# A change to a kernel

A Trainium2 kernel in raw Bass. Each change is traced through the code before it is run; then its result is given, and at the end why.

## The inputs

The reference program's inputs, by name, type and shape:

~~~text
x: float32 [8, 128, 128]
ctx_1024: float32 [8, 128, 128]
mask_BxSxS2_ik1: int32 [8, 128, 128]
L0_attn_w_q: float32 [16, 64, 128]
L0_attn_w_k: float32 [16, 64, 128]
L0_attn_w_v: float32 [16, 64, 128]
L0_attn_w_o: float32 [128, 1024]
L0_xattn_Wq: float32 [128, 128]
L0_xattn_bq: float32 [128]
L0_xattn_Wk: float32 [128, 128]
L0_xattn_bk: float32 [128]
L0_xattn_Wv: float32 [128, 128]
L0_xattn_bv: float32 [128]
L0_xattn_Wo: float32 [128, 128]
L0_xattn_bo: float32 [128]
L0_ffn_router_w: float32 [8, 128]
L0_ffn_w_gate: float32 [8, 256, 128]
L0_ffn_w_up: float32 [8, 256, 128]
L0_ffn_w_down: float32 [8, 128, 256]
~~~

## The kernel

This version passes the check below. Parts that the changes do not touch are left out, as marked.

~~~python
from contextlib import ExitStack
import concourse.bass as bass
from concourse import mybir
F32 = mybir.dt.float32
F32R = mybir.dt.float32r
BF16 = mybir.dt.bfloat16
I32 = mybir.dt.int32
ALU = mybir.AluOpType
ACT = mybir.ActivationFunctionType
AX_X = mybir.AxisListType.X
P = 128
EPS = 1e-5
# ... lines 13 to 16 left out
def spread(ap, axis, count):
    wide = ap.unsqueeze(axis)
    shape = list(wide.shape)
    shape[axis] = count
    return wide.broadcast_to(shape)
def build_decoder(nc, x, xT, ctxT, mask, wqT, wkT, wvT, woT, cwqT, cwkT, cwvT, cwoT, cbq, cbk, cbv, cbo,
                  parts, routerT, gateT, upT, down, out):
    B, S, D = x.shape
    H, DQ = 16, 64
    HC, DC = 16, 8
    E = routerT.shape[1]
    F = gateT.shape[1] // E
    NG = H // 4
    FB = F // P
    KB = E * FB
    CH = 256
    NCH = B * S // CH
    TB = CH // P
# ... lines 35 to 41 stand in the diff
    assert (S, D, H * DQ, HC * DC) == (P, P, 1024, D)
    with ExitStack() as ctx:
        def sb(name, shape, dt=F32):
            return ctx.enter_context(nc.sbuf_tensor(name, shape, dt))
        def sem(name):
            return ctx.enter_context(nc.semaphore(name))
        x_tok = sb("x_tok", [P, B, D])
        xT_all = sb("xT_all", [P, (B + 2) * S])
        ctxT_all = sb("ctxT_all", [P, (B + 2) * S])
        mask_add = sb("mask_add", [P, B, S], BF16)
        raw = sb("raw", [P, 2 * E * F])
        w_raw = raw[:, 0:3 * H * DQ].rearrange("p (a c) -> p a c", a=3)
# ... lines 54 to 59 left out
        cwq_sb = sb("cwq_sb", [P, 4, P])
# ... lines 61 to 63 left out
        cbq_sb = sb("cbq_sb", [P, 4])
# ... lines 65 to 67 left out
        gu_hi = sb("gu_hi", [P, 2, E * F], F32R)
        gu_lo = sb("gu_lo", [P, 2, E * F], F32R)
        down_sb = sb("down_sb", [P, KB, D])
# ... lines 71 to 75 left out
        qkT = sb("qkT", [P, 2, H // 2, 2 * S])
        v_sb = sb("v_sb", [P, H, DQ + 1])
        nmax_s = sb("nmax_s", [P, H])
        masked_s = sb("masked_s", [P, 2, 4, S])
        probs_s = sb("probs_s", [P, 2, 4, S])
        probsT_s = sb("probsT_s", [P, 2, 4, S])
# ... lines 82 to 87 left out
        x1 = sb("x1", [P, D])
# ... lines 89 to 92 left out
        x1T = sb("x1T", [P, S])
# ... lines 94 to 97 left out
        q_f = sb("q_f", [P, 4, S])
# ... lines 99 to 105 left out
        probs_c = sb("probs_c", [P, 2, 4, S])
        probsT_c = sb("probsT_c", [P, 2, 4, S])
        rsum_c = sb("rsum_c", [P, HC])
        ccat = sb("ccat", [P, HC, DC])
        ccatT = sb("ccatT", [P, S])
        res2 = sb("res2", [P, D])
        stat2 = sb("stat2", [P, 6])
        mv2 = sb("mv2", [P, 4])
        x2_cur = sb("x2_cur", [P, D])
        x2T_cur = sb("x2T_cur", [P, S])
        x2_all = sb("x2_all", [P, B, D])
        x2T_hi = sb("x2T_hi", [P, B * S], F32R)
        x2T_lo = sb("x2T_lo", [P, B * S], F32R)
        logits = sb("logits", [P, B, E])
        r_m = sb("r_m", [P, 4, B])
        r_a = sb("r_a", [P, 6, B, E])
# ... lines 122 to 131 stand in the diff
        keep1, keep2, hot1, hot2, s2 = [
            free_s[:, 2 * TB * D + i * B * E:2 * TB * D + (i + 1) * B * E].rearrange("p (b e) -> p b e", b=B)
            for i in range(5)]
        stat3 = sb("stat3", [P, TB, 6])
        mv3 = sb("mv3", [P, TB, 4])
        bank = [ctx.enter_context(nc.psum_tensor(f"bank{i}", [P, 512], F32)) for i in range(8)]
# ... lines 138 to 148 stand in the diff
        stored = sem("stored")
        consts = sem("consts")
        mask_set = sem("mask_set")
# ... lines 152 to 154 left out
        gu_split = sem("gu_split")
# ... lines 156 to 160 left out
        maxed = {k: sem(f"maxed_{k}") for k in "sc"}
        exped = {k: sem(f"exped_{k}") for k in "sc"}
        turned = {k: sem(f"turned_{k}") for k in "sc"}
        turned_evac = {k: sem(f"turned_evac_{k}") for k in "sc"}
# ... lines 165 to 167 left out
             "ctx_ready ctx_copied mask_ready ck_proj cv_proj ck_evac cv_evac x1T_ps x1T_evac cq_proj cq_evac k_hi_done "
             "q_hi_done x1bo_done stack_k stack_q rec_c ccat_norm").split()]
        (ccatT_ps, ccatT_evac, wo_c, res2_done, stat2_done, aggr2_done, var2_done, pow2_done, x2_ready, x2T_ps,
# ... lines 171 to 180 stand in the diff
        def wait_apart(eng, *waits):
            waits = [(s, v if isinstance(v, int) else eng.snap(eng.to_reg(v), min_val=0)) for s, v in waits]
            eng.wait_ge(consts, 2)
            for s, v in waits:
                wait(eng, s, v)
        def slots(eng, slot):
            slot(0, 0, True, False, False)
            slot(1, 1, True, True, False)
            with eng.Fori(1, B // 2) as pair:
                slot(pair * 2, 0, True, True, True)
                slot(pair * 2 + 1, 1, True, True, True)
            slot(B, 0, False, True, True)
# ... lines 193 to 195 left out
        def _(sp):
# ... lines 197 to 206 left out
            sp.dma_start(cbrow[:, 0, :], cbv.rearrange("(a d) -> a d", a=1).broadcast_to([P, D])).then_inc(ld_cw, 16)
            sp.dma_start(cbrow[:, 1, :], cbo.rearrange("(a d) -> a d", a=1).broadcast_to([P, D])).then_inc(ld_cw, 16)
# ... lines 209 to 213 left out
            sp.dma_start(down_sb[:], down).then_inc(ld_down, 16)
# ... lines 215 to 221 left out
        def _(pool):
# ... lines 223 to 239 left out
            for e in range(E):
                last = pool.memset(pos[:, :, e:e + 1], float(e - E))
# ... lines 242 to 257 left out
            def slot(n, odd, do_self, do_cross, do_post):
# ... lines 259 to 266 left out
                if do_self:
                    pool.wait_ge(ld_gu, 32)
                    raw = gu_raw[:, :, bass.ds(n * WP, WP)]
# ... lines 270 to 279 left out
                if do_post:
                    wait_apart(pool, (x2_ready, l + 1))
# ... lines 282 to 284 left out
                    pool.tensor_copy(hi, x2T_cur[:]).then_inc(x2_split, 1)
                    wait_apart(pool, (x2_split, 2 * l + 1))
                    pool.tensor_tensor(lo, x2T_cur[:], hi.bitcast(F32), ALU.subtract).then_inc(x2_split, 1)
                if do_self:
                    wait_apart(pool, (maxed["c"], NG * n), (mask_set, 1))
# ... lines 290 to 294 left out
            for c in range(NCH):
                for tb in range(TB):
                    pool.wait_ge(var3_done, c * TB + tb + 1)
# ... lines 298 to 300 left out
        def _(act):
            act.dma_start(w_raw[:, 1, :], wkT).then_inc(ld_wk, 16)
            act.dma_start(ctxT_all[:, 0:B * S], ctxT).then_inc(ld_ctx, 16)
            act.dma_start(xT_all[:, 2 * S:B * S], xT[:, 2 * S:B * S]).then_inc(ld_xT_rest, 16)
            act.dma_start(mask_all, mask.rearrange("b q t -> q b t")).then_inc(ld_mask, 16)
            act.dma_start(x_tok[:], x.rearrange("b q d -> q b d")).then_inc(ld_x, 16)
            for i, cols in W_PARTS:
                act.wait_ge((ld_wq, ld_wk, ld_wv)[i], 16)
                act.activation(w_hi[:, i, cols], w_raw[:, i, cols], ACT.Copy, scale=W_SCALE[i]).then_inc(w_hi_done, 1)
            def exp(kind, g, n):
                masked, probs, nmax = (masked_s, probs_s, nmax_s) if kind == "s" else (masked_c, probs_c, nmax_c)
                act.wait_ge(maxed[kind], NG * n + g + 1)
                wait(act, turned[kind], NG * n + g - 1)
                for i in range(4):
# ... lines 315 to 320 stand in the diff
                    act.wait_ge(qk_proj, 4 * n + p + 1)
                    act.copy(qkT[:, :, p, :], (SA, SB_)[p % 2][:].rearrange("p (a c) -> p a c", a=2)).then_inc(qk_evac, 1)
                def evac_x1T():
                    act.wait_ge(x1T_ps, m + 1)
                    act.copy(x1T[:], TB_[:, 0:S]).then_inc(x1T_evac, 1)
                def round_q():
                    if do_cross:
                        act.wait_ge(cq_evac, m + 1)
                        wait(act, stack_q, m)
                        act.activation(q_hi[:], q_f[:], ACT.Copy, scale=part[:, 0:1]).then_inc(q_hi_done, 1)
# ... lines 331 to 337 stand in the diff
                        exp(*order[i])
                first = isinstance(n, int) and n == 0
                def evac_k(a):
                    wait(act, stack_k, n)
# ... lines 342 to 344 left out
                    for c in range(2):
                        s = 2 * a + c
                        last = act.activation(k_f[:, s, :], k_banks(first)[a][:, c * 2 * S:(c + 1) * 2 * S], ACT.Identity,
                                              bias=cb[:, 1, s:s + 1])
                    last.then_inc(ck_evac, 1)
                def round_k():
                    act.wait_ge(ck_evac, n + 2)
                    act.activation(k_hi[:], k_f[:], ACT.Copy, scale=part[:, 1:2]).then_inc(k_hi_done, 2)
                if do_self and not odd:
# ... lines 354 to 361 left out
                    if do_cross:
                        evac_x1T()
                    for p in range(4, 7):
                        evac_qk(p)
# ... lines 366 to 378 stand in the diff
                        act.wait_ge(ones_set, 1)
                    evac_v(0, OS)
                    at(1)
                    if odd:
                        round_q()
                    evac_v(1, TC)
# ... lines 385 to 387 left out
                if do_self and not odd:
                    round_k()
                for i in range(len(order) + 1):
                    if 2 <= i < len(order):
                        at(i)
                    if i and order[i - 1][0] == "c" and do_cross:
                        g = order[i - 1][1]
# ... lines 395 to 414 stand in the diff
            dve.memset(cv[:], 1.0).then_inc(ones_set, 1)
            dve.wait_ge(ones_set, 1)
            for done, (i, cols) in enumerate(W_PARTS):
                dve.wait_ge(w_hi_done, done + 1)
# ... lines 419 to 425 stand in the diff
                    waits.append((mask_ready, n + 1))
# ... lines 427 to 442 stand in the diff
                r = rsum_s[:, 4 * g:4 * g + 4]
                dve.reciprocal(r, o[:, :, DQ]).then_inc(rec_s, 1)
                dve.wait_ge(rec_s, NG * n + g + 1)
                dve.tensor_tensor(cat[:, g], o[:, :, 0:DQ], spread(r, 2, DQ),
                                  ALU.mult).then_inc(cat_norm, 1)
            def evac_catT(a, n):
                dve.wait_ge(catT_ps, 2 * n + a + 1)
                dve.tensor_copy(catT[:, 4 * a:4 * a + 4, :].rearrange("p c t -> p (c t)"), TC[:]).then_inc(catT_evac, 1)
            def statistics(res, stat, mv, sems, n):
                res_done, stat_done, aggr_done, var_done = sems
                dve.wait_ge(res_done, n + 1)
                dve.bn_stats(stat, res).then_inc(stat_done, 1)
                wait_apart(dve, (stat_done, n + 1))
# ... lines 456 to 468 stand in the diff
                    dve.scalar_tensor_tensor(out=q_stack[:], in0=q_f[:], scalar=part[:, 2:3], in1=q_hi[:].bitcast(F32),
                                             op0=ALU.mult, op1=ALU.add).then_inc(stack_q, 1)
                if odd:
                    at(0, group_max)
# ... lines 473 to 478 stand in the diff
                    dve.wait_ge(wo_c, l + 1)
# ... lines 480 to 490 stand in the diff
                    dve.wait_ge(ld_cw, 160)
                    wait(dve, mixed["c"], NG * m)
                    for a in range(2):
                        last = dve.tensor_tensor(cv[:, a * HC:(a + 1) * HC, 0:DC],
# ... lines 495 to 505 stand in the diff
                    if i == AT_X2 - 1 and do_post:
                        dve.wait_ge(pow2_done, l + 1)
                        dve.tensor_scalar(x2_cur[:], res2[:], mv2[:, 0:1], mv2[:, 3:4], ALU.subtract,
                                          ALU.mult).then_inc(x2_ready, 1)
                    if i >= 1 and order[i - 1][0] == "s" and do_self:
                        normalise_s(order[i - 1][1], n)
                    if i in AT_CAT and do_self:
                        evac_catT(AT_CAT.index(i), n)
                    if i == AT_LOGITS and do_post:
# ... lines 515 to 520 stand in the diff
                    dve.scalar_tensor_tensor(out=k_stack[:], in0=k_f[:], scalar=part[:, 3:4], in1=k_hi[:].bitcast(F32),
                                             op0=ALU.mult, op1=ALU.add).then_inc(stack_k, 2)
                if do_self:
                    dve.wait_ge(wo_s, n + 1)
                    dve.wait_ge(ld_x, 16)
                    dve.tensor_tensor(res1[:], OS[:, 0:D], x_tok[:, bass.ds(n, 1), :].rearrange("p a d -> p (a d)"),
                                      ALU.add).then_inc(res1_done, 1)
                    statistics(res1[:], stat1[:], mv1, (res1_done, stat1_done, aggr1_done, var1_done), n)
                if do_cross:
                    o = OC[:, 0:HC * (DC + 1)].rearrange("p (h v) -> p h v", h=HC)
                    dve.wait_ge(mixed["c"], NG * m + NG)
                    dve.reciprocal(rsum_c[:], o[:, :, DC]).then_inc(rec_c, 1)
                    dve.wait_ge(rec_c, m + 1)
                    dve.tensor_tensor(ccat[:], o[:, :, 0:DC], spread(rsum_c[:], 2, DC),
                                      ALU.mult).then_inc(ccat_norm, 1)
                if do_self:
                    dve.wait_ge(pow1_done, n + 1)
                    wait(dve, x1T_ps, n)
                    wait(dve, x1bo_done, n)
                    dve.tensor_scalar(x1[:], res1[:], mv1[:, 0:1], mv1[:, 3:4], ALU.subtract,
                                      ALU.mult).then_inc(x1_ready, 1)
            slots(dve, slot)
            steps = [0]
# ... lines 544 to 549 stand in the diff
            d1, d2, t, u, e1, e2 = (r_a[:, i] for i in range(6))
            def wide(v):
                return spread(v, 2, E)
            tt = dve.tensor_tensor
            dve.wait_ge(logit_evac, B)
            def one_hot(dst, scores, top):
                step(tt(dst, scores, wide(top), ALU.is_equal))
                step(tt(dst, dst, pos[:], ALU.mult))
                step(dve.tensor_reduce(i1, dst, AX_X, ALU.min))
                step(tt(dst, pos[:], wide(i1), ALU.is_equal))
            def far(dst, diff, top):
                step(dve.scalar_tensor_tensor(out=dst, in0=s, scalar=-1.0, in1=s, op0=ALU.mult, op1=ALU.max))
# ... lines 562 to 569 left out
            step(dve.tensor_reduce(z1, s2[:], AX_X, ALU.max))
            step(tt(d2, s, wide(z1), ALU.subtract))
            far(keep2[:], d2, z1)
            step(tt(d2, s2[:], wide(z1), ALU.subtract))
            dve.engine_nop().then_inc(r_exp_in, 1)
            one_hot(hot2[:], s2[:], z1)
            dve.wait_ge(r_exp, 1)
            step(tt(e1, e1, keep1[:], ALU.mult))
            step(tt(e2, e2, keep2[:], ALU.mult))
            step(dve.tensor_reduce(z1, e1, AX_X, ALU.add))
            step(dve.tensor_reduce(z2, e2, AX_X, ALU.add))
            step(dve.reciprocal(z1, z1))
# ... lines 582 to 603 stand in the diff
            def statistics_of_y(c, tb):
                b = c * TB + tb
                dve.wait_ge(combined, (c * E + E - 1) * TB + tb + 1)
                dve.bn_stats(stat3[:, tb, :], acc[:, tb, :]).then_inc(stat3_done, 1)
                dve.wait_ge(stat3_done, b + 1)
                dve.bn_aggr(mv3[:, tb, 0:2], stat3[:, tb, :]).then_inc(aggr3_done, 1)
                dve.wait_ge(aggr3_done, b + 1)
                dve.tensor_scalar(mv3[:, tb, 2:3], mv3[:, tb, 1:2], EPS, None, ALU.add).then_inc(var3_done, 1)
            def normalise_y(c, tb):
                b = c * TB + tb
                dve.wait_ge(pow3_done, b + 1)
                wait(dve, stored, 16 * TB * c)
# ... lines 616 to 633 stand in the diff
                (wh, wl), (xh, xl) = w, xs
# ... lines 635 to 645 stand in the diff
                    rows, toks = slice(64 * (h % 2), 64 * (h % 2) + 64), slice(half * S, (half + 1) * S)
# ... lines 647 to 654 stand in the diff
                rows = slice(32 * j, 32 * j + 32)
                for i in range(4):
# ... lines 657 to 665 stand in the diff
                last.then_inc(turned[kind], 1)
            def mix_s(g, n):
                pe.wait_ge(turned_evac["s"], NG * n + g + 1)
                if g == 0:
                    pe.wait_ge(v_evac, 2 * n + 2)
                else:
                    pe.wait_ge(cat_norm, NG * n + g)
                for i, h in enumerate(GROUPS[g]):
                    last = pe.matmul(OS[:, i * (DQ + 1):(i + 1) * (DQ + 1)], probsT_s[:, g % 2, i, :], v_sb[:, h, :],
                                     start=True, stop=True)
                last.then_inc(mixed["s"], 1)
            def mix_c(j, m, half):
                pe.wait_ge(turned_evac["c"], NG * m + j + 1)
                for i in range(4):
                    h = 4 * j + i
                    last = pe.matmul(OC[:, h * (DC + 1):(h + WIDE) * (DC + 1)], probsT_c[:, j % 2, i, :],
                                     cv[:, half * HC + h:half * HC + h + WIDE, :].rearrange("p h v -> p (h v)"),
                                     start=True, stop=True)
                last.then_inc(mixed["c"], 1)
            def turn_cat(a, n):
                pe.wait_ge(cat_norm, NG * n + 2 * a + 2)
                for i in range(4):
                    g, half = 2 * a + i // 2, i % 2
                    last = pe.transpose(TC[:, i * P:(i + 1) * P],
                                        cat[:, g, 2 * half:2 * half + 2, :].rearrange("p h v -> p (h v)"), ident[:])
                last.then_inc(catT_ps, 1)
            def slot(n, odd, do_self, do_cross, do_post):
                m, l = n - 1, n - 2
                first = isinstance(n, int) and n == 0
                def project_qk(p):
# ... lines 696 to 704 left out
                    cols = slice(p * P, (p + 1) * P)
                    for a in range(2):
                        last = split_product(b[:, a * 2 * S:(a + 1) * 2 * S], (w_hi[:, a, cols], w_lo[:, a, cols]),
                                             (x_hi[:], x_lo[:]))
                    last.then_inc(qk_proj, 1)
                def project_v(c):
# ... lines 711 to 717 left out
                    cols, toks = slice(c * 512, (c + 1) * 512), slice(odd * S, (odd + 1) * S)
                    pe.matmul(b[:], x_hi[:, toks], w_hi[:, 2, cols], start=True, stop=False)
                    pe.matmul(b[:], x_hi[:, toks], w_lo[:, 2, cols], start=False, stop=False)
                    pe.matmul(b[:], x_lo[:, toks], w_hi[:, 2, cols], start=False, stop=True).then_inc(v_proj, 1)
                def turn_ccat():
                    pe.wait_ge(ccat_norm, l + 1)
                    pe.transpose(TB_[:, 0:S], ccat[:].rearrange("p h v -> p (h v)"), ident[:]).then_inc(ccatT_ps, 1)
                def project_out_c():
                    pe.wait_ge(ccatT_evac, l + 1)
                    pe.matmul(OC[:, 0:D], ccatT[:], cwo_sb[:], start=True, stop=True).then_inc(wo_c, 1)
                def turn_x1():
# ... lines 729 to 731 left out
                    pe.transpose(TB_[:, 0:S], x1[:], ident[:]).then_inc(x1T_ps, 1)
                def turn_x2():
                    pe.wait_ge(x2_ready, l + 1)
                    pe.transpose(OC[:, 0:S], x2_cur[:], ident[:]).then_inc(x2T_ps, 1)
                def project_kc(a):
# ... lines 737 to 740 left out
                    for c in range(2):
                        s = 2 * a + c
                        last = split_product(b[:, c * 2 * S:(c + 1) * 2 * S], (cwk_hi[:, s, :], cwk_lo[:, s, :]),
                                             (ctx_hi[:], ctx_lo[:]))
                    last.then_inc(ck_proj, 1)
                def project_vc():
                    pe.wait_ge(x1T_evac, m + 1)
                    pe.wait_ge(ctx_copied, m + 2)
                    for a in range(2):
                        last = pe.matmul(TB_[:, a * D:(a + 1) * D], ctx_cur[:, a * S:(a + 1) * S], cwv_sb[:], start=True,
                                         stop=True)
                    last.then_inc(cv_proj, 2)
                def project_qc():
                    pe.wait_ge(x1T_evac, m + 1)
# ... lines 755 to 771 stand in the diff
                        project_qk(1)
                        if not first:
# ... lines 774 to 793 stand in the diff
                        project_qk(7)
                    score(0)
                    score(1)
                    if do_self:
# ... lines 798 to 802 left out
                            pe.wait_ge(ck_evac, 2)
                else:
                    score(0)
# ... lines 806 to 815 stand in the diff
                        project_v(1)
                    if do_cross:
                        project_qc()
                        project_vc()
                for i in range(len(order) + 1):
                    score(i + 2)
                    if not do_cross and i < len(order) and live[order[i][0]]:
                        keep_warm(5)
                    if i < len(order) and live[order[i][0]]:
                        if i == 1 and do_cross:
                            pe.wait_ge(x1T_evac, m + 1)
                            if odd:
                                pe.wait_ge(cv_evac, m + 2)
                        if i == 2 and do_self:
# ... lines 830 to 836 stand in the diff
                            pe.wait_ge(logit_evac, l + 1)
                        if kind == "s":
# ... lines 839 to 844 stand in the diff
                        turn_x2()
                    if i == AT_LOGITS and do_post:
                        pe.wait_ge(x2T_evac, l + 1)
                        pe.matmul(OC[:, 0:E], x2T_cur[:], router_sb[:], start=True, stop=True).then_inc(logit_ps, 1)
                    if i == AT_OUT and do_self:
                        pe.wait_ge(catT_evac, 2 * n + 2)
                        if first:
                            pe.wait_ge(ld_wo, 16)
                        for k in range(2 * NG):
                            last = pe.matmul(OS[:, 0:D], catT[:, k, :], wo_sb[:, k, :], start=(k == 0),
# ... lines 855 to 892 stand in the diff
    from concourse.bass_utils import run_bass_kernel_spmd
    a = {k: np.asarray(v) for k, v in inputs.items()}
    B, S, D = a["x"].shape
    w_o = a["L0_attn_w_o"]
    H, DQ, _ = a["L0_attn_w_q"].shape
    E, F, _ = a["L0_ffn_w_gate"].shape
    order = [h for group in head_order(H) for h in group]
    wo_rows = w_o.T.reshape(H, DQ, D)[order].reshape(H * DQ // P, P, D)
    down = a["L0_ffn_w_down"].transpose(0, 2, 1).reshape(E * F // P, P, D)
    row = np.arange(P)
    stack = 8 * (4 * (row // 32) + np.arange(4)[:, None]) + row % 8
    r = row % 32 // 8
# ... lines 905 to 936 left out
~~~

## The check

Each version is built for the chip and then run in the instruction-level simulator with its race detector on. The run must end, and the outputs must be finite and agree with the reference within bounds. A version can fail by a data race, a semaphore race, a deadlock, NaN or inf, wrong values, a read of memory that it has not written, or a refusal by the build. The simulator fills memory that was never written with NaN and refuses most reads of bytes that still belong to an earlier tile.

## Change 1, to the kernel above

~~~diff
--- before.py
+++ after.py
@@ -35,7 +35,15 @@
     WP = E * F // B
     GROUPS = head_order(H)
     ORDER = [("s", 0), ("s", 1), ("s", 2), ("c", 0), ("s", 3), ("c", 1), ("c", 2), ("c", 3)]
+    CROSS_ONLY = [("c", j) for j in range(4)]
     AT_X2, AT_LOGITS, AT_CAT, AT_OUT = 1, 2, (3, 6), 7
+    FILL = {(B, "ccat"): [0], (B, "out"): [1], (B, "x1"): [2], (B, "q"): [3, 4], (B, 0): [5, 6], (B, 1): [7],
+            (B, 2): [8], (B, 3): [9], (B, 4): [10, 11], (B + 1, "ccat"): [12], (B + 1, "out"): [13, 14],
+            (B + 1, 0): [15]}
+    assert sum(FILL.values(), []) == list(range(KB))
+    def fill(n, place, work):
+        for k in FILL.get((n, place), ()) if isinstance(n, int) else ():
+            work(k)
     W_PARTS = [(0, slice(0, 512)), (1, slice(0, 512)), (0, slice(512, 1024)), (1, slice(512, 1024)), (2, slice(0, 1024))]
     W_SCALE = (DQ ** -0.5, 1.0, 1.0)
     WIDE = 10
@@ -122,10 +130,9 @@
         pos = sb("pos", [P, B, E])
         dense_w = sb("dense_w", [P, B, E])
         w_cur = sb("w_cur", [P, TB, E])
-        NS = 3
-        NH = 4
-        silu = probs_s[:].rearrange("p a h t -> p (a h t)")[:, 0:NS * CH].rearrange("p (a t) -> p a t", a=NS)
-        hid = masked_s[:].rearrange("p a h t -> p (a h t)").rearrange("p (a t) -> p a t", a=NH)
+        NS = 4
+        silu = probs_s[:].rearrange("p a h t -> p (a h t)").rearrange("p (a t) -> p a t", a=NS)
+        hid = [raw[:].rearrange("p (k t) -> p k t", k=KB), qkT[:].rearrange("p a k t -> p (a k) t")]
         free_s = probsT_s[:].rearrange("p a h t -> p (a h t)")
         acc = free_s[:, 0:TB * D].rearrange("p (a d) -> p a d", a=TB)
         y_out = free_s[:, TB * D:2 * TB * D].rearrange("p (a d) -> p a d", a=TB)
@@ -138,11 +145,13 @@
         SA, SB_, SC, TA, TB_, TC, OS, OC = bank
         SCORES = (SA, SB_, SC)
         TURNED = (TA, TB_, TC)
+        def q_bank(do_self):
+            return SC if do_self else SB_
         def k_banks(first):
             return (OC, SC) if first else (SC, TC)
-        PLACE = {group: i for i, group in enumerate(ORDER)}
-        GU_BANK = bank[0:4]
-        Y_BANK = [bank[4], bank[6]]
+        Y_BANK = [TA, TB_, OS]
+        def gu_bank(i):
+            return (OS, TC, SC)[i % 3] if i < KB else (SA, SB_, SC, TC)[i % 4]
         ld_xT, ld_xT_rest, ld_wq, ld_wk, ld_wv, ld_x, ld_ctx, ld_mask, ld_wo, ld_cw, ld_gu, ld_down = [
             sem(f"ld_{n}") for n in "xT xT_rest wq wk wv x ctx mask wo cw gu down".split()]
         cw_ready = sem("cw_ready")
@@ -171,10 +180,14 @@
          x2T_evac, logit_ps, logit_evac, x2_split) = [sem(n) for n in (
              "ccatT_ps ccatT_evac wo_c res2_done stat2_done aggr2_done var2_done pow2_done x2_ready x2T_ps "
              "x2T_evac logit_ps logit_evac x2_split").split()]
-        (r_step, r_exp_in, r_exp, dense_ready, w_cur_set, acc_set, gated, silued, hid_done, down_ps, combined, chained,
+        (r_step, r_exp_in, r_exp, dense_ready, w_cur_set, acc_set, gated, silued, gate_done, hid_done, down_ps, combined, chained,
          stat3_done, aggr3_done, var3_done, pow3_done, y_ready) = [sem(n) for n in (
-             "r_step r_exp_in r_exp dense_ready w_cur_set acc_set gated silued hid_done down_ps combined chained "
+             "r_step r_exp_in r_exp dense_ready w_cur_set acc_set gated silued gate_done hid_done down_ps combined chained "
              "stat3_done aggr3_done var3_done pow3_done y_ready").split()]
+        def groups(n, do_self):
+            return [(k, g, n if k == "s" else n - 1) for k, g in (ORDER if do_self else CROSS_ONLY)]
+        def banks(i, do_self):
+            return (SCORES[i % 3], TURNED[i % 3]) if do_self else (SCORES[i % 2], TURNED[i % 2])
         def wait(eng, s, value):
             if not isinstance(value, int) or value > 0:
                 eng.wait_ge(s, value)
@@ -315,6 +328,14 @@
                     last = act.activation(probs[:, g % 2, i, :], masked[:, g % 2, i, :], ACT.Exp, scale=-1.0,
                                           bias=nmax[:, 4 * g + i:4 * g + i + 1])
                 last.then_inc(exped[kind], 1)
+            def gate(i):
+                act.wait_ge(gated, i + 1)
+                wait(act, hid_done, i - NS + 1)
+                g = gu_bank(i)[:, 0:CH]
+                if i < KB:
+                    act.activation(silu[:, i % NS, :], g, ACT.Tanh, scale=0.5).then_inc(silued, 1)
+                else:
+                    act.activation(silu[:, i % NS, :], g, ACT.Silu).then_inc(silued, 1)
             def slot(n, odd, do_self, do_cross, do_post):
                 m, l = n - 1, n - 2
                 def evac_qk(p):
@@ -331,7 +352,7 @@
                 def evac_v(c, b):
                     act.wait_ge(v_proj, 2 * n + c + 1)
                     act.copy(v_sb[:, 8 * c:8 * c + 8, 0:DQ], b[:].rearrange("p (h v) -> p h v", v=DQ)).then_inc(v_evac, 1)
-                order = [(k, g, n if k == "s" else m) for k, g in ORDER]
+                order = groups(n, do_self)
                 live = {"s": do_self, "c": do_cross}
                 def at(i):
                     if live[order[i][0]]:
@@ -366,13 +387,23 @@
                     round_q()
                     evac_qk(7)
                     at(0)
-                elif do_cross:
+                elif do_cross and odd:
                     at(0)
                     evac_x1T()
-                    if not odd:
-                        round_q()
-                elif odd:
+                elif do_cross:
+                    fill(n, "ccat", gate)
+                    fill(n, "out", gate)
+                    evac_x1T()
+                    fill(n, "x1", gate)
+                    round_q()
+                    fill(n, "q", gate)
                     at(0)
+                    at(1)
+                elif do_self and odd:
+                    at(0)
+                if not do_cross and do_post:
+                    fill(n, "ccat", gate)
+                    fill(n, "out", gate)
                 if do_self:
                     wait(act, mixed["s"], NG * n)
                     if first:
@@ -395,20 +426,20 @@
                         act.wait_ge(turned["c"], NG * m + g + 1)
                         wait(act, mixed["c"], NG * m + g - 1)
                         act.copy(probsT_c[:, g % 2].rearrange("p h t -> p (h t)"),
-                                 TURNED[(i - 1) % 3][:]).then_inc(turned_evac["c"], 1)
+                                 banks(i - 1, do_self)[1][:]).then_inc(turned_evac["c"], 1)
+                    fill(n, i, gate)
                     if i == AT_X2 + 1 and do_post:
                         act.wait_ge(x2T_ps, l + 1)
                         act.copy(x2T_cur[:], OC[:, 0:S]).then_inc(x2T_evac, 1)
             slots(act, slot)
-            act.wait_ge(r_exp_in, 1)
-            act.activation(r_a[:, 4:6].rearrange("p a b e -> p (a b e)"),
-                           r_a[:, 0:2].rearrange("p a b e -> p (a b e)"), ACT.Exp).then_inc(r_exp, 1)
-            for c in range(NCH):
-                for k in range(KB):
-                    i = c * KB + k
-                    act.wait_ge(gated, i + 1)
-                    wait(act, hid_done, i - NS + 1)
-                    act.activation(silu[:, i % NS, :], GU_BANK[i % 4][:, 0:CH], ACT.Silu).then_inc(silued, 1)
+            for i in range(KB, 2 * KB):
+                gate(i)
+                if i == KB + 11:
+                    act.wait_ge(r_exp_in, 1)
+                    act.activation(r_a[:, 4:6].rearrange("p a b e -> p (a b e)"),
+                                   r_a[:, 0:2].rearrange("p a b e -> p (a b e)"), ACT.Exp).then_inc(r_exp, 1)
+            for i in range(2 * KB, NCH * KB):
+                gate(i)
         @block.vector
         def _(dve):
             dve.memset(v_sb[:], 1.0)
@@ -419,7 +450,7 @@
                 dve.scalar_tensor_tensor(out=w_lo[:, i, cols], in0=w_raw[:, i, cols], scalar=W_SCALE[i],
                                          in1=w_hi[:, i, cols].bitcast(F32), op0=ALU.mult,
                                          op1=ALU.subtract).then_inc(w_lo_done, 1)
-            def group_max(kind, g, n):
+            def group_max(kind, g, n, b):
                 masked, nmax, add = (masked_s, nmax_s, causal) if kind == "s" else (masked_c, nmax_c, mask_cur)
                 waits = [(scored[kind], NG * n + g + 1), (exped[kind], NG * n + g - 1)]
                 if kind == "c" and g == 0:
@@ -427,16 +458,15 @@
                 wait_apart(dve, *waits)
                 for i in range(4):
                     last = dve.tensor_tensor_reduce(
-                        out=masked[:, g % 2, i, :], in0=SCORES[PLACE[kind, g] % 3][:, i * S:(i + 1) * S], in1=add[:], scale=-1.0,
+                        out=masked[:, g % 2, i, :], in0=b[:, i * S:(i + 1) * S], in1=add[:], scale=-1.0,
                         scalar=3e38, op0=ALU.add, op1=ALU.min, accum_out=nmax[:, 4 * g + i:4 * g + i + 1])
                 last.then_inc(maxed[kind], 1)
-            def evac_turned(kind, g, n):
+            def evac_turned(kind, g, n, b):
                 if kind == "c":
                     return
                 dve.wait_ge(turned["s"], NG * n + g + 1)
                 wait(dve, mixed["s"], NG * n + g - 1)
-                dve.tensor_copy(probsT_s[:, g % 2].rearrange("p h t -> p (h t)"), TURNED[PLACE[kind, g] % 3][:])\
-                    .then_inc(turned_evac["s"], 1)
+                dve.tensor_copy(probsT_s[:, g % 2].rearrange("p h t -> p (h t)"), b[:]).then_inc(turned_evac["s"], 1)
             def normalise_s(g, n):
                 o = OS[:, 0:4 * (DQ + 1)].rearrange("p (h v) -> p h v", h=4)
                 dve.wait_ge(mixed["s"], NG * n + g + 1)
@@ -456,13 +486,26 @@
                 dve.bn_aggr(mv[:, 0:2], stat).then_inc(aggr_done, 1)
                 dve.wait_ge(aggr_done, n + 1)
                 dve.tensor_scalar(mv[:, 2:3], mv[:, 1:2], EPS, None, ALU.add).then_inc(var_done, 1)
+            def hidden(i):
+                c, k = i // KB, i % KB
+                dve.wait_ge(silued, i + 1)
+                wait(dve, down_ps, (c - 2) * E + k // FB + 1 if c >= 2 else 0)
+                b, t = gu_bank(i), silu[:, i % NS, :]
+                if c == 0:
+                    dve.scalar_tensor_tensor(out=t, in0=t, scalar=1.0, in1=b[:, 0:CH], op0=ALU.add,
+                                             op1=ALU.mult).then_inc(gate_done, 1)
+                    dve.wait_ge(gate_done, i + 1)
+                    dve.scalar_tensor_tensor(out=hid[c % 2][:, k, :], in0=t, scalar=0.5, in1=b[:, CH:2 * CH],
+                                             op0=ALU.mult, op1=ALU.mult).then_inc(hid_done, 1)
+                else:
+                    dve.tensor_tensor(hid[c % 2][:, k, :], t, b[:, CH:2 * CH], ALU.mult).then_inc(hid_done, 1)
             def slot(n, odd, do_self, do_cross, do_post):
                 m, l = n - 1, n - 2
-                order = [(k, g, n if k == "s" else m) for k, g in ORDER]
+                order = groups(n, do_self)
                 live = {"s": do_self, "c": do_cross}
                 def at(i, f):
                     if 0 <= i < len(order) and live[order[i][0]]:
-                        f(*order[i])
+                        f(*order[i], banks(i, do_self)[f is evac_turned])
                 def stack_of_q():
                     dve.wait_ge(q_hi_done, m + 1)
                     wait(dve, scored["c"], NG * m)
@@ -473,6 +516,7 @@
                 if do_post:
                     dve.wait_ge(ccatT_ps, l + 1)
                     dve.tensor_copy(ccatT[:], TB_[:, 0:S]).then_inc(ccatT_evac, 1)
+                    fill(n, "ccat", hidden)
                 if odd:
                     at(1, group_max)
                 if do_post:
@@ -480,11 +524,13 @@
                     dve.wait_ge(x1bo_done, l + 1)
                     dve.tensor_tensor(res2[:], OC[:, 0:D], x1bo[:], ALU.add).then_inc(res2_done, 1)
                     statistics(res2[:], stat2[:], mv2, (res2_done, stat2_done, aggr2_done, var2_done), l)
+                    fill(n, "out", hidden)
+                fill(n, "x1", hidden)
                 if do_cross:
                     if not do_post:
                         dve.wait_ge(cw_ready, 2)
                     dve.wait_ge(cq_proj, m + 1)
-                    dve.tensor_tensor(q_f[:], SC[:].rearrange("p (s t) -> p s t", s=4), spread(cbq_sb[:], 2, S),
+                    dve.tensor_tensor(q_f[:], q_bank(do_self)[:].rearrange("p (s t) -> p s t", s=4), spread(cbq_sb[:], 2, S),
                                       ALU.add).then_inc(cq_evac, 1)
                 if do_cross and odd:
                     dve.wait_ge(cv_proj, m + 2)
@@ -495,11 +541,15 @@
                                                  TB_[:, a * D:(a + 1) * D].rearrange("p (h v) -> p h v", v=DC),
                                                  cbrow[:, 0, :].rearrange("p (h v) -> p h v", v=DC), ALU.add)
                     last.then_inc(cv_evac, 2)
-                if not odd:
+                if do_self and not odd:
                     at(0, group_max)
                     at(1, group_max)
                 if do_cross:
                     stack_of_q()
+                fill(n, "q", hidden)
+                if not do_self:
+                    at(0, group_max)
+                    at(1, group_max)
                 for i in range(len(order) + 1):
                     at(i, evac_turned)
                     at(i + 2, group_max)
@@ -515,6 +565,7 @@
                         dve.wait_ge(logit_ps, l + 1)
                         dve.tensor_copy(logits[:, bass.ds(l, 1), :].rearrange("p a e -> p (a e)"),
                                         OC[:, 0:E]).then_inc(logit_evac, 1)
+                    fill(n, i, hidden)
                 if do_self and not odd:
                     dve.wait_ge(k_hi_done, n + 2)
                     wait(dve, scored["c"], NG * n)
@@ -544,6 +595,8 @@
             def step(ins):
                 steps[0] += 1
                 ins.then_inc(r_step, 1)
+                if steps[0] % 3 < 2 and steps[0] // 3 * 2 + steps[0] % 3 < KB:
+                    hidden(KB + steps[0] // 3 * 2 + steps[0] % 3)
                 dve.wait_ge(r_step, steps[0])
             s = logits[:]
             m1, i1, z1, z2 = (r_m[:, i, :] for i in range(4))
@@ -582,22 +635,19 @@
             step(dve.reciprocal(z2, z2))
             step(tt(hot1[:], hot1[:], wide(z1), ALU.mult))
             step(tt(hot2[:], hot2[:], wide(z2), ALU.mult))
-            step(tt(dense_w[:], hot1[:], hot2[:], ALU.add))
-            def hidden(i):
-                dve.wait_ge(silued, i + 1)
-                wait(dve, down_ps, (i // FB) - NH // FB + 1)
-                dve.tensor_tensor(hid[:, i % NH, :], silu[:, i % NS, :], GU_BANK[i % 4][:, CH:2 * CH],
-                                  ALU.mult).then_inc(hid_done, 1)
+            tt(dense_w[:], hot1[:], hot2[:], ALU.add).then_inc(dense_ready, 1)
             def combine(c, e):
                 ce = c * E + e
                 dve.wait_ge(down_ps, ce + 1)
+                if ce == 0:
+                    dve.wait_ge(dense_ready, 1)
                 for tb in range(TB):
                     b = c * TB + tb
                     if e == 0:
                         wait(dve, y_ready, b - TB + 1)
                     else:
                         dve.wait_ge(combined, (ce - 1) * TB + tb + 1)
-                    dve.scalar_tensor_tensor(out=acc[:, tb, :], in0=Y_BANK[ce % 2][:, tb * P:(tb + 1) * P],
+                    dve.scalar_tensor_tensor(out=acc[:, tb, :], in0=Y_BANK[ce % 3][:, tb * P:(tb + 1) * P],
                                              scalar=dense_w[:, b, e:e + 1],
                                              in1=x2_all[:, b, :] if e == 0 else acc[:, tb, :],
                                              op0=ALU.mult, op1=ALU.add).then_inc(combined, 1)
@@ -616,18 +666,21 @@
                 dve.tensor_scalar(y_out[:, tb, :], acc[:, tb, :], mv3[:, tb, 0:1], mv3[:, tb, 3:4],
                                   ALU.subtract, ALU.mult).then_inc(y_ready, 1)
             for c in range(NCH + 1):
-                for i in range(KB if c < NCH else TB + 2):
-                    if c < NCH:
-                        hidden(c * KB + i)
-                    if c and i == 1:
-                        combine(c - 1, E - 1)
-                    if c and 2 <= i < 2 + TB:
-                        statistics_of_y(c - 1, i - 2)
-                    if c and i == 1 + TB:
+                for e in range(E if c < NCH else 3):
+                    if c + e:
+                        if e == 0:
+                            combine(c - 1, E - 1)
+                        elif c < NCH:
+                            combine(c, e - 1)
+                    if c + 2 < NCH:
+                        for fb in range(FB):
+                            hidden((c + 2) * KB + e * FB + fb)
+                    if c and e == 1:
+                        for tb in range(TB):
+                            statistics_of_y(c - 1, tb)
+                    if c and e == 2:
                         for tb in range(TB):
                             normalise_y(c - 1, tb)
-                    if c < NCH and i % FB == FB - 1 and i > FB:
-                        combine(c, i // FB - 1)
         @block.tensor
         def _(pe):
             def split_product(dst, w, xs, start=True):
@@ -635,11 +688,24 @@
                 pe.matmul(dst, wh, xh, start=start, stop=False)
                 pe.matmul(dst, wh, xl, start=False, stop=False)
                 return pe.matmul(dst, wl, xh, start=False, stop=True)
+            def gate_up(i):
+                c, k = i // KB, i % KB
+                b = gu_bank(i)
+                if k == 0:
+                    pe.wait_ge(x2_split, 2 * TB * (c + 1))
+                    if c == 0:
+                        pe.wait_ge(gu_split, 2 * B)
+                wait(pe, hid_done, i - 2 if i < KB else i - 3)
+                toks = slice(c * CH, (c + 1) * CH)
+                cols = slice(k * P, (k + 1) * P)
+                for a in range(2):
+                    last = split_product(b[:, a * CH:(a + 1) * CH], (gu_hi[:, a, cols], gu_lo[:, a, cols]),
+                                         (x2T_hi[:, toks], x2T_lo[:, toks]))
+                last.then_inc(gated, 1)
             def keep_warm(times):
                 for _ in range(times):
                     pe.matmul(OC[:], x_hi[:, 0:S], w_hi[:, 2, 0:512], start=True, stop=True)
-            def score_s(g, n, half):
-                b = SCORES[PLACE["s", g] % 3]
+            def score_s(g, n, half, b):
                 if not half and g < 2:
                     pe.wait_ge(qk_evac, 4 * n + 7 + g)
                 for i, h in enumerate(GROUPS[g]):
@@ -647,8 +713,7 @@
                     last = pe.matmul(b[:, i * S:(i + 1) * S], qkT[rows, 0, h // 2, toks], qkT[rows, 1, h // 2, toks],
                                      start=True, stop=True)
                 last.then_inc(scored["s"], 1)
-            def score_c(j, m, half):
-                b = SCORES[PLACE["c", j] % 3]
+            def score_c(j, m, half, b):
                 if j == 0:
                     pe.wait_ge(stack_q, m + 1)
                     pe.wait_ge(stack_k, m + 2 - half)
@@ -657,9 +722,8 @@
                     last = pe.matmul(b[:, i * S:(i + 1) * S], q_stack[rows, i, :],
                                      k_stack[rows, i, half * S:(half + 1) * S], start=True, stop=True)
                 last.then_inc(scored["c"], 1)
-            def turn(kind, g, n):
+            def turn(kind, g, n, b):
                 probs = probs_s if kind == "s" else probs_c
-                b = TURNED[PLACE[kind, g] % 3]
                 pe.wait_ge(exped[kind], NG * n + g + 1)
                 for i in range(4):
                     last = pe.transpose(b[:, i * S:(i + 1) * S], probs[:, g % 2, i, :], ident[:])
@@ -755,17 +819,20 @@
                     if do_self and not odd:
                         pe.wait_ge(ck_evac, n + 1)
                     for s in range(4):
-                        last = pe.matmul(SC[:, s * S:(s + 1) * S], cwq_sb[:, s, :], x1T[:], start=True, stop=True)
+                        last = pe.matmul(q_bank(do_self)[:, s * S:(s + 1) * S], cwq_sb[:, s, :], x1T[:], start=True, stop=True)
                     last.then_inc(cq_proj, 1)
-                order = [(k, g, n if k == "s" else m) for k, g in ORDER]
+                order = groups(n, do_self)
                 live = {"s": do_self, "c": do_cross}
                 def score(i):
                     if i < len(order):
                         kind, g, row = order[i]
-                        if i == 2 and do_cross:
+                        if i == (2 if do_self else 1) and do_cross:
                             pe.wait_ge(cq_evac, m + 1)
+                        if do_cross and not do_self and i >= 2:
+                            pe.wait_ge(maxed["c"], NG * m + i - 1)
                         if live[kind]:
-                            (score_s if kind == "s" else score_c)(g, row, odd if kind == "s" else 1 - odd)
+                            (score_s if kind == "s" else score_c)(g, row, odd if kind == "s" else 1 - odd,
+                                                                  banks(i, do_self)[0])
                 if not odd:
                     if do_self:
                         project_qk(0)
@@ -774,20 +841,24 @@
                             project_kc(0)
                     if do_post:
                         turn_ccat()
+                        fill(n, "ccat", gate_up)
                     if do_self:
                         project_qk(2)
                         if not first:
                             project_kc(1)
                     if do_post:
                         project_out_c()
+                        fill(n, "out", gate_up)
                     if do_self:
                         project_qk(3)
                     if do_cross:
                         turn_x1()
+                        fill(n, "x1", gate_up)
                     if do_self:
                         project_qk(4)
                     if do_cross:
                         project_qc()
+                        fill(n, "q", gate_up)
                     if do_self:
                         project_qk(5)
                         project_qk(6)
@@ -806,10 +877,12 @@
                     score(1)
                     if do_post:
                         turn_ccat()
+                        fill(n, "ccat", gate_up)
                     if do_self:
                         project_v(0)
                     if do_post:
                         project_out_c()
+                        fill(n, "out", gate_up)
                     if do_cross:
                         turn_x1()
                     if do_self:
@@ -830,7 +903,7 @@
                             pe.wait_ge(v_evac, 2 * n + 2)
                         if i == 5 and do_self:
                             pe.wait_ge(catT_evac, 2 * n + 1)
-                        turn(*order[i])
+                        turn(*order[i], banks(i, do_self)[1])
                     if i >= 1 and live[order[i - 1][0]]:
                         kind, g, row = order[i - 1]
                         if (kind, g) == ("c", 0) and do_post:
@@ -839,6 +912,7 @@
                             mix_s(g, row)
                         else:
                             mix_c(g, row, 1 - odd)
+                    fill(n, i, gate_up)
                     if i in AT_CAT and do_self:
                         turn_cat(AT_CAT.index(i), n)
                     if i == AT_X2 and do_post:
@@ -855,38 +929,25 @@
                                              stop=(k == 2 * NG - 1))
                         last.then_inc(wo_s, 1)
             slots(pe, slot)
-            def gate_up(c, k):
-                i = c * KB + k
-                b = GU_BANK[i % 4]
-                wait(pe, hid_done, i - 3)
-                toks = slice(c * CH, (c + 1) * CH)
-                cols = slice(k * P, (k + 1) * P)
-                for a in range(2):
-                    last = split_product(b[:, a * CH:(a + 1) * CH], (gu_hi[:, a, cols], gu_lo[:, a, cols]),
-                                         (x2T_hi[:, toks], x2T_lo[:, toks]))
-                last.then_inc(gated, 1)
             def down_product(c, e):
                 ce = c * E + e
                 pe.wait_ge(hid_done, (ce + 1) * FB)
-                wait(pe, combined, TB * (ce - 1))
+                wait(pe, combined, TB * (ce - 2))
                 for tb in range(TB):
                     for fb in range(FB):
-                        i = ce * FB + fb
-                        last = pe.matmul(Y_BANK[ce % 2][:, tb * P:(tb + 1) * P],
-                                         hid[:, i % NH, tb * P:(tb + 1) * P], down_sb[:, e * FB + fb, :],
+                        last = pe.matmul(Y_BANK[ce % 3][:, tb * P:(tb + 1) * P],
+                                         hid[c % 2][:, e * FB + fb, tb * P:(tb + 1) * P], down_sb[:, e * FB + fb, :],
                                          start=(fb == 0), stop=(fb == FB - 1))
                 last.then_inc(down_ps, 1)
-            pe.wait_ge(x2_split, 2 * B)
-            pe.wait_ge(gu_split, 2 * B)
+            for i in range(KB, 2 * KB):
+                gate_up(i)
             pe.wait_ge(ld_down, 16)
-            pe.wait_ge(exped["c"], NG * B)
             for c in range(NCH):
                 for e in range(E):
-                    for fb in range(FB):
-                        gate_up(c, e * FB + fb)
-                    if c or e:
-                        down_product(*((c, e - 1) if e else (c - 1, E - 1)))
-            down_product(NCH - 1, E - 1)
+                    down_product(c, e)
+                    if c + 2 < NCH:
+                        for fb in range(FB):
+                            gate_up((c + 2) * KB + e * FB + fb)
 def kernel(**inputs):
     import numpy as np
     import concourse.bacc as bacc
~~~

### Trace

1. Hunks in order.
- Constants: `CROSS_ONLY`, the `FILL` table and `fill`; `AT_X2, AT_LOGITS, AT_CAT, AT_OUT = 1, 2, (3, 6), 7` stays.
- Buffers: `silu` becomes four blocks over `probs_s`; `hid` becomes `raw` and `qkT`; `NH` goes.
- Banks: `q_bank`, three `Y_BANK`s, `gu_bank` (OS, TC, SC for i < KB, otherwise SA, SB_, SC, TC); `PLACE` and `GU_BANK` go.
- Semaphore `gate_done`; helpers `groups` and `banks`.
- act: `gate`, a new branch for slot B, fills, router exp moved to after gate 27.
- dve: bank arguments, `hidden` with a tanh form for c == 0, fills, `q_bank`, hidden calls inside `step`, `dense_ready` on the last router op, reordered tail.
- pe: `gate_up` moved earlier, bank arguments, a `maxed` wait in `score`, fills, all of chunk 1 before the first `down_product`.

2. Shapes. The assert gives KB = 16, so E*F = 2048. `raw` is 2*E*F = 4096 floats, viewed as 16 x 256. `qkT` is 2*8*256 = 4096, also 16 x 256. `probs_s` is 1024 = 4 x 256. All views fit, and no buffer grows.

3. Does `gate_up(0)` in slot B overwrite OS while it is still read? OS last held the output projection of row B-1, read by `dve.tensor_tensor(res1[:], OS[:, 0:D], ...)`. Slot B begins on pe with `turn_ccat`, whose `pe.wait_ge(ccat_norm, l + 1)` has l = B-2, so it needs the increment of slot B-1. On dve that increment comes after `statistics`, whose `dve.wait_ge(res_done, n + 1)` has already seen res1 complete. OS is free.

4. TC at `gate_up(1)`: its last reader was `evac_catT`, and pe passed `pe.wait_ge(catT_evac, 2 * n + 2)` at i = 7 of slot B-1. SC at `gate_up(2)`: its last user was c1 at i = 5, and the turn of c1 waited on `exped`, which waited on `maxed`. SB_ for the query projection: its last user was c3, covered the same way. These close.

5. Is `raw` still being read by Pool when `hidden(0)` writes it? `gate_up(0)` waits `gu_split` at 2*B and `x2_split` at 4; `hidden(0)` waits `silued`, which follows `gated`. The split lines are partly left out, but the wait is for the full count that the old code used. `silu` over `probs_s`: pe's transposes of s groups precede the matmul that raises `gated`, and the Trainium skill's TensorE page says matmuls complete in program order. No race is visible there.

6. Bank reuse counts. For i < 16 the period is 3 and the wait is `i - 2`: i = 3 needs hid_done 1, which is hidden(0). For i >= 16 the period is 4 and the wait is `i - 3`: i = 18 on SC needs 15, covering i = 14; i = 19 on TC needs 16, covering 13. OS as the third Y bank comes after `gate_up(31)`, which waits hid_done 28. The counts hold.

7. The start of slot B (even, do_self False, do_cross and do_post True), with m = B-1 and l = B-2.
- pe: turn_ccat, gate_up(0), project_out_c, gate_up(1), turn_x1, gate_up(2), project_qc, gate_up(3) and (4), score(0), score(1).
- act: gate 0, gate 1, evac_x1T, gate 2, round_q, gates 3 and 4, exp c0, exp c1.
- dve: ccatT copy, hidden 0, res2 and statistics, hidden 1, hidden 2, cq_evac, stack_of_q, hidden 3 and 4, group_max 0 and 1.

`gate_up(3)` needs hid_done 1 and `gate_up(4)` needs 2, both issued earlier on dve and not dependent on those matmuls. `score(0)` needs stack_q, which precedes hidden(3). No cycle up to here.

8. The group loop of slot B on pe. `len(order)` is 4, with order c0, c1, c2, c3. Trip i = 0: score(2) waits `maxed` NG*m + 1, met by group_max 0; turn(c0) waits `exped`, met by exp c0; then `fill` issues gate_up(5) and (6), waiting hid_done 3 and 4, which hidden(2) and hidden(3) supply.

Trip i = 1: score(3) waits maxed NG*m + 2, met by group_max 1; turn(c1) waits exp c1, also met. Then `order[i - 1]` is order[0] = ("c", 0). The code says `if (kind, g) == ("c", 0) and do_post:` and `pe.wait_ge(logit_evac, l + 1)`, which means B-1.

9. Who can bring `logit_evac` to B-1? Its only printed increment is dve's `dve.tensor_copy(logits[...], OC[:, 0:E]).then_inc(logit_evac, 1)`, once per do_post slot, preceded by `dve.wait_ge(logit_ps, l + 1)`. Slots 2 to B-1 have given B-2 increments. The missing one belongs to slot B and needs this slot's `logit_ps`.

`logit_ps` is raised by `pe.matmul(OC[:, 0:E], x2T_cur[:], router_sb[:], ...)` under `if i == AT_LOGITS and do_post`, which is trip i = 2 of the same pe loop. `turn_x2` is under `i == AT_X2` and sits later in trip 1, after the stalled wait. Pe therefore waits for an increment that depends on two of its own later instructions.

10. Could the old placement explain the line? With `ORDER`, c0 has index 3, so the wait sat at i = 4, after the logits at i = 2. In slot B the old code used that full order with the s groups dead. The change moves c0 to index 0 through `groups(n, do_self)`, while neither the wait nor `AT_LOGITS` moves. In the normal slots the order is unchanged, so only slot B stalls.

11. Can reordering rescue it? The pe queue may pull only weight loads ahead; matmuls stay in program order, and the wait is on the pe stream itself. The other engines stop in turn: act needs `x2T_ps` after its trip-2 work, and dve needs `logit_ps` at trip 2.

12. Remaining places. Slot B+1's call is left out. The new `scalar_tensor_tensor` takes in0 from SBUF and in1 from PSUM, one PSUM tensor input each, so it is legal on VectorE. `gate_done` orders the two steps. The router's `step` hidden calls write `qkT`, long unused by then. The tail is never reached.

13. Weighing. The bank reuses and aliases before the stall are ordered by printed waits, and no build rule appears broken. The wait for `logit_evac` B-1 in trip 1 of slot B cannot be met on any schedule, because its producer chain starts behind it on the same engine. The forecast is a deadlock in slot B.

Verdict before the run: it deadlocks (chance of passing: 3 in 100).

### Result

The version deadlocked.

~~~text
DeadlockException: Deadlock detected!
simulate(): machine quiescent with 18 timeline(s) still parked — deadlock:
  core 0 I-1727: parked on SemWait { wait: SyncWait { sync_type: semaphore, id: 187, ant_name: Some("silued"), wait_mode: sem_ge_imm, wait_value: Some(8), wait_reg: None }, receive_overhead_ns: 7 }
  core 0 I-3113: parked on SemWait { wait: SyncWait { sync_type: semaphore, id: 178, ant_name: Some("logit_evac"), wait_mode: sem_ge_imm, wait_value: Some(7), wait_reg: None }, receive_overhead_ns: 12 }
  core 0 I-380: parked on SemWait { wait: SyncWait { sync_type: semaphore, id: 176, ant_name: Some("x2T_evac"), wait_mode: sem_ge_imm, wait_value: Some(7), wait_reg: None }, receive_overhead_ns: 35 }
[cut]
~~~

## Trying a fix

Steps 8 to 10: `logit_evac` 7 is pe's wait; `silued` 8 (`hidden(7)`) and likely Pool's `x2T_evac` 7 follow; the rest is cut. Non-self slots need logits in trip 0. Mended too: `step` skips `hidden(16)`; `combine(c, 0)` awaits `y_ready` from the later `normalise_y(c - 1)`.

~~~diff
--- before.py
+++ after.py
@@ -429,5 +429,5 @@
                                  banks(i - 1, do_self)[1][:]).then_inc(turned_evac["c"], 1)
                     fill(n, i, gate)
-                    if i == AT_X2 + 1 and do_post:
+                    if i == (AT_X2 + 1 if do_self else 0) and do_post:
                         act.wait_ge(x2T_ps, l + 1)
                         act.copy(x2T_cur[:], OC[:, 0:S]).then_inc(x2T_evac, 1)
@@ -562,5 +562,5 @@
                     if i in AT_CAT and do_self:
                         evac_catT(AT_CAT.index(i), n)
-                    if i == AT_LOGITS and do_post:
+                    if i == (AT_LOGITS if do_self else 0) and do_post:
                         dve.wait_ge(logit_ps, l + 1)
                         dve.tensor_copy(logits[:, bass.ds(l, 1), :].rearrange("p a e -> p (a e)"),
@@ -596,6 +596,7 @@
                 steps[0] += 1
                 ins.then_inc(r_step, 1)
-                if steps[0] % 3 < 2 and steps[0] // 3 * 2 + steps[0] % 3 < KB:
-                    hidden(KB + steps[0] // 3 * 2 + steps[0] % 3)
+                k = steps[0] - 1
+                if k % 3 < 2 and k // 3 * 2 + k % 3 < KB:
+                    hidden(KB + k // 3 * 2 + k % 3)
                 dve.wait_ge(r_step, steps[0])
             s = logits[:]
@@ -668,4 +669,7 @@
             for c in range(NCH + 1):
                 for e in range(E if c < NCH else 3):
+                    if c and e == 1:
+                        for tb in range(TB):
+                            normalise_y(c - 1, tb)
                     if c + e:
                         if e == 0:
@@ -676,10 +680,7 @@
                         for fb in range(FB):
                             hidden((c + 2) * KB + e * FB + fb)
-                    if c and e == 1:
+                    if c and e == 0:
                         for tb in range(TB):
                             statistics_of_y(c - 1, tb)
-                    if c and e == 2:
-                        for tb in range(TB):
-                            normalise_y(c - 1, tb)
         @block.tensor
         def _(pe):
@@ -916,7 +917,7 @@
                     if i in AT_CAT and do_self:
                         turn_cat(AT_CAT.index(i), n)
-                    if i == AT_X2 and do_post:
+                    if i == (AT_X2 if do_self else 0) and do_post:
                         turn_x2()
-                    if i == AT_LOGITS and do_post:
+                    if i == (AT_LOGITS if do_self else 0) and do_post:
                         pe.wait_ge(x2T_evac, l + 1)
                         pe.matmul(OC[:, 0:E], x2T_cur[:], router_sb[:], start=True, stop=True).then_inc(logit_ps, 1)
~~~

In trip 0 of slot B, `x2_cur`, `turn_x2`, the copy, the logits and `logit_evac` all precede the c0 mix, and none needs `hidden(5)`. The tail now normalises before `acc` is overwritten, and `hidden` covers 16 to 31. The risk is the router's partly left-out step count: at least 23 steps are needed in all, and at most 18 before `r_exp_in`. Left-out Pool lines could also hide a race, but a pass seems more likely. Chance of passing: 74 in 100.

The patched version passed the check.

The run confirms that all three mends together let the program end with right values, though not on a chip. No run tested the `step` or tail hunk alone. The patch cures the stall. "Non-self slots need logits in trip 0" is too strict: only slot B has a live c0 whose mix is guarded. There, on PE, the logits may come anywhere after `gate_up(6)` and before the c0 mix in trip 1, as long as ACT's copy stays between `gate(6)` and `gate(7)` and DVE's copy ahead of `hidden(7)`. It gives up work between `turn_x2()` and PE's `x2T_evac` wait. The step bounds rested on left-out lines, and the pass bears them out.

## Why change 1 failed

The deciding rule comes from the code: an in-order stream cannot pass a wait fed by its own later instruction. The Trainium skill's TensorE page lets only LDWEIGHTS move ahead, with matmuls in program order, so a chip would hang too (not run). Before the change, index 3 put the guard of OC in trip 4, after the logits in trip 2.

Two slips stood behind the stall. A schedule must issue each block once: `step` adds one before its test, so without the mend DVE issues 63 `hidden` calls, and the last `down_product` waits for `hid_done` 64.

Where one engine both waits for a buffer's release and issues the instruction that leads to it, that instruction must come before the wait. For c = 1, `combine(1, 0)` at e = 1 waits for `y_ready` 1, while `normalise_y(0)` stood at e = 2. The old loop normalised at i = 1 + TB = 3, no later than the first `combine(c, 0)`. Both slips are read from the code.

The trace in hindsight. The forecast was right, and steps 8 to 10 decided it. Step 11 misplaces two stops. One is "dve needs `logit_ps` at trip 2". DVE stops earlier, in trip 1, where `fill(n, i, hidden)` calls `hidden(7)`. ACT's "trip-2 work" is likewise behind `gate(7)` in trip 1.

Step 12 accepted the `step` calls without enumerating them: they begin at `hidden(17)`, and the patched version subtracts one first. Step 6's "The counts hold" is false for the same reason: with `hidden(16)` missing, the wait of `gate_up(20)` for `hid_done` 17 would be met by `hidden(17)`, not by the work on block 16 in SA. "The tail is never reached" left a further deadlock unread, `combine(c, 0)` ahead of `normalise_y(c - 1)`.

Steps 5 and 12 rest partly on left-out lines. The first result settles only the cycle. The passing run met no race in the bank and alias uses, but it tested none of them alone.

To carry over. When a change shortens or reorders a work list, recompute the trip of every wait keyed to an item and of every producer keyed to a fixed index, and check that everything the producer needs from the waiting engine still comes before the wait, also where the need runs through other engines. Then enumerate the calls of each new schedule, and read on past the first stall.
